# A change to a kernel

A Trainium2 kernel in raw Bass. Each change is traced through the code before it is run; then its result is given, and at the end why.

## The inputs

The reference program's inputs, by name, type and shape:

~~~text
x: float32 [4096, 128]
adj: float32 [4096, 4096]
L0_gnn_W: float32 [128, 256]
L0_gnn_b: float32 [128]
L1_gnn_W: float32 [128, 128]
L1_gnn_b: float32 [128]
L2_gnn_W_msg: float32 [128, 128]
L2_gnn_b_msg: float32 [128]
L2_gnn_W_ih: float32 [384, 128]
L2_gnn_W_hh: float32 [384, 128]
L2_gnn_b_ih: float32 [384]
L2_gnn_b_hh: float32 [384]
L3_gnn_W1: float32 [128, 128]
L3_gnn_b1: float32 [128]
L3_gnn_W2: float32 [128, 128]
L3_gnn_b2: float32 [128]
~~~

## The kernel

This version passes the check below. Parts that the changes do not touch are left out, as marked.

~~~python
import concourse.bass as bass
from concourse import mybir
from collections import namedtuple
from contextlib import ExitStack
P = 128
N = 4096
BLK = 512
TPB = BLK // P
NB = N // BLK
NT = N // P
UK = 2
HALVES = TPB // UK
UNITS = NB * HALVES
SLOTS = 10
STAGED = 6
BANKS = 4
TOPK = 4
GSLOTS = 8
(IDENT, W_SELF, W_NEIGH, W_L1, W_MSG, W_IR, W_IZ, W_IN, W_HR, W_HZ, W_HN, W_LAP1, W_LAP2,
 ROW_L1, ROW_LAP1, ROW_LAP2) = range(16)
(C_L0, C_MSG, C_IR, C_IZ, C_IN, C_HR, C_HZ, C_HN) = range(8)
PACK = 16 * P + 8
Visit = namedtuple("Visit", "n b u feeds split")
Pending = namedtuple("Pending", "us engine p b name")
SPLIT_US, WHOLE_US = 1.38, 1.73
VECTOR_US, VECTOR_ROWS_US, BEHIND_US = 1.22, 6.0, 0.0
LEAD = {"PE": 0, "ACT": 4, "DVE": 3}
CHAIN = {
    0: (("ACT", "move_out", 2.3), ("PE", "natural", 2.5), ("DVE", "degrees", 5.5), ("ACT", "degree_roots", 5.5),
        ("DVE", "residual", 6.0), ("ACT", "roots", 7.0), ("DVE", "normalise", 7.0), ("PE", "h_transposes", 10.0),
        ("ACT", "rectify", 10.5), ("PE", "operand", 11.5), ("ACT", "operand_out", 12.0), ("DVE", "operand_rest", 19.0)),
    1: (("DVE", "add_out", 0.3), ("ACT", "move_out", 0.3), ("PE", "natural", 1.8), ("DVE", "l1_rows", 3.5),
        ("ACT", "squares", 6.0), ("DVE", "square_floor", 7.5), ("ACT", "norms", 8.0), ("DVE", "residual", 9.5),
        ("ACT", "roots", 12.5), ("DVE", "normalise", 12.5), ("PE", "h_transposes", 15.3), ("ACT", "rectify", 17.3),
        ("PE", "operand", 18.0), ("ACT", "operand_out", 19.3), ("DVE", "operand_rest", 19.8)),
    2: (("DVE", "add_out", 0.3), ("ACT", "move_out", 4.5), ("PE", "gates_rz", 5.8), ("ACT", "sigmoids", 9.5),
        ("PE", "gates_n", 10.0), ("DVE", "reset", 12.5), ("ACT", "candidate", 15.5), ("DVE", "update", 15.5),
        ("PE", "natural", 21.2), ("DVE", "residual", 23.8), ("ACT", "roots", 26.0), ("DVE", "normalise", 26.0),
        ("PE", "h_transposes", 28.8), ("ACT", "rectify", 28.8), ("PE", "operand", 31.0),
        ("ACT", "operand_out", 33.5), ("DVE", "operand_rest", 35.0)),
    3: (("DVE", "add_out", 0.3), ("ACT", "move_out", 0.3), ("PE", "natural", 1.8), ("DVE", "lap_rows", 3.0),
        ("PE", "z_transposes", 5.5), ("ACT", "z_out", 6.5), ("ACT", "squares", 7.0), ("DVE", "z_rest", 7.2),
        ("DVE", "square_parts", 9.0), ("PE", "square_row", 11.0), ("ACT", "aug_out", 12.0)),
}
STAGGER = {0: 11.0, 1: 16.0, 2: 14.0, 3: 9.0}
OWN_US = {0: 2.2, 1: 1.9, 2: 7.9, 3: 1.8}
FILL = 6
LAST_US, NEAR_US, NEAR_FIRST = 1.7, 5.4, 8.0
UNITS_A_TILE, UNITS_AHEAD = 2.95, 3
SPLIT_EVERY = 8
class Plan:
    def __init__(self):
        self.visits, self.due = [], {"PE": {}, "ACT": {}, "DVE": {}}
        self.rank, self.spans, self.at_hand = {}, {}, {}
        self.us, self.begun, self.pending = 0.0, 0.0, []
        self.vector_us = 0.0
        left = {(p, b): set(range(NB)) for p in range(4) for b in range(NB)}
        for p in range(4):
            order = list(range(NB)) if p % 2 == 0 else list(range(NB))[::-1]
            newest, early, filled = order[0], 0, 0
            while p and filled < FILL:
                b = order[early]
                early, filled = early + 1, filled + len(left[p, b] - {newest})
                for kb in sorted(left[p, b] - {newest}):
                    self.visit(p, b, kb, left, False)
            for b in order[:early]:
                if newest in left[p, b]:
                    self.visit(p, b, newest, left, False)
                self.finish(p, b)
            for b in order[early:]:
                while left[p, b]:
                    self.visit(p, b, self.next_of(p, b, left), left, p < 3)
                if (p + 1, b, p) in self.spans:
                    self.pending.append(Pending(self.us + (12.0 if p == 2 else 0.3), "ACT", p + 1, b, "part_out"))
                self.finish(p, b)
        self.rows_end = len(self.visits)
        self.place(0.0, flush=True)
        ended = [b * HALVES + half for b in sorted(range(NB), key=lambda b: self.rank[3, b]) for half in range(HALVES)]
        self.beside = {}
        for c in range(28):
            v = self.last_visit(c % 2, ended[c // 2], False)
            at = 8 + c // 3 * 4 + c % 3
            self.beside.setdefault(at if at < NT - 2 else NT - 1, []).append(v)
        for u in ended[:6]:
            self.beside[NT - 1].append(self.last_visit(2, u, False))
        self.search_end = len(self.visits)
        for b in range(2):
            for u in ended[-HALVES:]:
                self.last_visit(b, u, False)
        for b in range(2, NB):
            for u in range(UNITS):
                if b > 2 or u not in ended[:6]:
                    self.last_visit(b, u, u % SPLIT_EVERY == SPLIT_EVERY // 2)
        opened = sorted(self.spans, key=lambda g: (self.spans[g][0], g[0]))
        self.bank = {g: i % BANKS for i, g in enumerate(opened)}
        self.bank_before = {g: opened[i - BANKS] for i, g in enumerate(opened) if i >= BANKS}
        self.near_due = {}
        for t in range(NT):
            at = self.search_end + int((NEAR_FIRST + NEAR_US * t) / LAST_US)
            if t % TPB == TPB - 1:
                at = max(at, self.search_end + 13, self.spans[4, t // TPB, 4][1] + 8)
            self.near_due.setdefault(min(at, len(self.visits)), []).append(t)
        self.split_count, n = {}, 0
        for v in self.visits:
            self.split_count[v.n], n = n, n + v.split
        self.moved, self.added = {}, {}
        for at in sorted(self.due["ACT"]):
            for name, p, b in self.due["ACT"][at]:
                if name in ("move_out", "part_out"):
                    self.moved[name, p, b] = len(self.moved) + 1
        for at in sorted(self.due["DVE"]):
            for name, p, b in self.due["DVE"][at]:
                if name == "add_out":
                    self.added[p, b] = len(self.added) + 1
        for b in range(NB):
            self.moved["move_out", 4, b] = len(self.moved) + 1
    def last_visit(self, b, u, split):
        n = len(self.visits)
        self.visits.append(Visit(n, b, u, (4,), split))
        self.spans.setdefault((4, b, 4), [n, n])[1] = n
        return self.visits[-1]
    def next_of(self, p, b, left):
        now = len(self.visits)
        fresh = [kb for kb in left[p, b] if p == 3 or (p, kb) not in self.rank]
        ready = [kb for kb in left[p, b] if self.at_hand.get((p + 1, kb), now + 1) <= now]
        return min(fresh) if fresh else min(ready, key=lambda kb: self.rank[p, kb]) if ready else \
            min(left[p, b], key=lambda kb: self.rank[p, kb])
    def visit(self, p, b, kb, left, may_share):
        if p and (p, kb) not in self.at_hand:
            self.place(0.0, flush=True)
        share = may_share and kb in left[p + 1, b] and self.at_hand.get((p + 1, kb), 1 << 20) <= len(self.visits)
        feeds = (p, p + 1) if share else (p,)
        for half in range(HALVES):
            n, split = len(self.visits), p > 0 or share
            if p == 0:
                self.vector_us = max(self.vector_us, self.us - 4 * VECTOR_US) + VECTOR_US
                split = split or b > 0 and self.vector_us + VECTOR_US <= self.us + SPLIT_US + BEHIND_US
                self.vector_us += split * VECTOR_US
            self.visits.append(Visit(n, b, kb * HALVES + half, feeds, split))
            for q in feeds:
                self.spans.setdefault((q, b, p), [n, n])[1] = n
            self.us += len(feeds) * SPLIT_US if split else WHOLE_US
            self.place(self.us)
        for q in feeds:
            left[q, b].discard(kb)
    def place(self, until, flush=False):
        now, kept = len(self.visits) - 1, []
        for s in sorted(self.pending):
            if s.us <= until or flush:
                at = now if flush else now + LEAD[s.engine]
                at = max(at, max(self.due[s.engine], default=0))
                self.due[s.engine].setdefault(at, []).append((s.name, s.p, s.b))
                if s.name == "operand_rest":
                    self.at_hand[s.p + 1, s.b] = at + 1
            else:
                kept.append(s)
        self.pending = kept
    def finish(self, p, b):
        self.rank[p, b] = sum(1 for q, _ in self.rank if q == p)
        begin = max(self.us, self.begun + STAGGER[p]) if self.rank[p, b] else self.us
        self.begun = begin
        for engine, name, after in CHAIN[p]:
            if name in ("add_out", "move_out"):
                if p in (0, 2) and name == "move_out" or (name == "add_out") == ((p, b, p - 1) in self.spans):
                    self.pending.append(Pending(self.us + after, engine, p, b, name))
            else:
                self.pending.append(Pending(begin + after, engine, p, b, name))
        self.us += OWN_US[p]
        if p == 0:
            self.vector_us = max(self.vector_us, self.us - 4 * VECTOR_US) + VECTOR_ROWS_US
PLAN = Plan()
class Steps:
    def __init__(self, eng, sem):
        self.eng, self.sem, self.n = eng, sem, 0
    def add(self, ins):
        ins.then_inc(self.sem, 1)
        self.n += 1
    def settle(self):
        self.eng.wait_ge(self.sem, self.n)
def gnn_stack(nc, x_in, at_in, pack_in, scaled_rows, out):
    fp32, bf16, u32, r32 = mybir.dt.float32, mybir.dt.bfloat16, mybir.dt.uint32, mybir.dt.float32r
    ALU, ACT = mybir.AluOpType, mybir.ActivationFunctionType
    ctx = ExitStack()
    with ctx:
        def sb(name, shape, dt=fp32):
            return ctx.enter_context(nc.sbuf_tensor(name, shape, dt))
        def sem(name):
            return ctx.enter_context(nc.semaphore(name))
        place = [(nc.sbuf_base + 31) // 32 * 32]
        def at(name, shape, dt, offset):
            return nc.alloc_sbuf_tensor_at(name, shape, dt, offset=offset)
        def take(name, kib):
            place[0] += kib * 1024
            ctx.enter_context(nc.sbuf_tensor(name, [P, kib * 256], fp32))
            return place[0] - kib * 1024
        even, odd_at, ring_at = take("area_even", 32), take("area_odd", 32), take("area_ring", 4 * SLOTS)
        a_at, b_at, hi_at = take("area_a", 16), take("area_b", 16), take("area_hi", 4 * STAGED)
        sums_at = take("area_sums", 16)
        G_hi = [at("G_even_hi", [P, NB, TPB, P], r32, even), at("G_odd_hi", [P, NB, TPB, P], r32, odd_at)]
        G_lo = [at("G_even_lo", [P, NB, TPB, P], r32, even + 16384),
                at("G_odd_lo", [P, NB, TPB, P], r32, odd_at + 16384)]
        z_lo = at("z_lo", [P, NB, BLK], r32, even)
        scores = [at("scores0", [P, N], fp32, hi_at), at("scores1", [P, N], fp32, even + 16384)]
        near = at("near", [P, TPB, P], fp32, even)
        landing = at("landing", [P, GSLOTS, TOPK, P], fp32, even + 16384)
        ring = at("ring", [P, SLOTS, UK, BLK], fp32, ring_at)
        A_lo = at("A_lo", [P, SLOTS, UK, BLK], r32, ring_at)
        in_a = at("in_a", [P, NB, BLK], fp32, a_at)
        G_last = at("G_last", [P, NB, TPB, P], fp32, a_at)
        in_b = at("in_b", [P, NB, BLK], fp32, b_at)
        z_hi = at("z_hi", [P, NB, BLK], r32, b_at)
        G_first = at("G_first", [P, NB, TPB, P], fp32, b_at)
        X = sb("X", [P, NB, TPB, P])
        A_hi = at("A_hi", [P, STAGED, UK, BLK], r32, hi_at)
        pack = sb("pack", [P, PACK])
        colsum = at("colsum", [P, TPB, BLK], fp32, sums_at)
        sq_aug = at("sq_aug", [P, NB, BLK], r32, sums_at)
        gate_r, new, gate_z, cand = (colsum[:, i, :] for i in range(4))
        rows_T = sb("rows_T", [P, 2, BLK])
        nat = sb("nat", [P, TPB, P])
        folded = nat[:, :, :].rearrange("p t f -> p (t f)")
        hn = sb("hn", [P, TPB, P])
        hTs = sb("hTs", [P, BLK])
        stats = sb("stats", [P, 2, TPB, 6])
        meanvar = sb("meanvar", [P, 2, TPB, 2])
        std = sb("std", [P, 2, TPB])
        rstd = sb("rstd", [P, TPB])
        degree = sb("degree", [P, NB, TPB])
        deg_pair = sb("deg_pair", [P, 2, TPB])
        deg_root = sb("deg_root", [P, 2, TPB])
        inv_root = sb("inv_root", [P, NB, 2, TPB])
        ssum = sb("ssum", [P, TPB])
        norm = sb("norm", [P, TPB])
        neg_sq = sb("neg_sq", [P, NT])
        sq_cols = sb("sq_cols", [P, TPB])
        sq_parts = sb("sq_parts", [P, TPB, 2], r32)
        ones2 = sb("ones2", [P, P], r32)
        ones = sb("ones", [P, 1])
        eps_ln = sb("eps_ln", [P, 1])
        eps_d2 = sb("eps_d2", [P, 1])
        gate_bias = sb("gate_bias", [P, 2])
        warm = sb("warm", [P, 1])
        best = rows_T[:, 0, 0:NT * 8].rearrange("p (t e) -> p t e", e=8)
        best_at = sb("best_at", [P, NT, 8], u32)
        simil = sb("simil", [P, NT, TOPK])
        deg2 = sb("deg2", [P, NT])
        root2 = sb("root2", [P, NT])
        d2inv = sb("d2inv", [P, NT])
        ps = ctx.enter_context(nc.psum_tensor("ps", [P, 8, BLK], fp32))
        TB, GB, AUX = 4, 5, 6
        w = lambda i: pack[:, i * P:(i + 1) * P]
        col = lambda i: pack[:, 16 * P + i:16 * P + i + 1]
        ident = w(IDENT)
        flat = lambda t, b: t[:, b, :, :].rearrange("p t f -> p (t f)")
        wide = lambda t: t[:, :, :].rearrange("p t f -> p (t f)")
        sums_of = lambda p, b: (in_a, in_b, in_b)[p - 1][:, b, :]
        pack_loaded, rest_loaded, consts_set = sem("pack_loaded"), sem("rest_loaded"), sem("consts_set")
        x_loaded = [sem(f"x_loaded{b}") for b in range(NB)]
        at_loaded = [sem(f"at_loaded{s}") for s in range(SLOTS)]
        used, summed = sem("used"), sem("summed")
        upper_ready, lower_ready = sem("upper_ready"), sem("lower_ready")
        moved, added = sem("moved"), sem("added")
        first_ready, firsthi_ready, firstlo_ready = sem("first_ready"), sem("firsthi_ready"), sem("firstlo_ready")
        nat_full = sem("nat_full")
        stats_ready, std_ready, hn_ready = sem("stats_ready"), sem("std_ready"), sem("hn_ready")
        hT_full, hTs_ready, g_full, g_ready = sem("hT_full"), sem("hTs_ready"), sem("g_full"), sem("g_ready")
        ghi_ready = sem("ghi_ready")
        raw_full, raw_ready = sem("raw_full"), sem("raw_ready")
        colsum_ready, degree_full = sem("colsum_ready"), sem("degree_full")
        pair_ready, root_ready, inv_ready = sem("pair_ready"), sem("root_ready"), sem("inv_ready")
        v_ready, ss_ready, ssmax_ready, norm_ready = sem("v_ready"), sem("ss_ready"), sem("ssmax_ready"), sem("norm_ready")
        rz_full, rz_ready, n_full, t_ready, n_ready, u_ready = (
            sem("rz_full"), sem("rz_ready"), sem("n_full"), sem("t_ready"), sem("n_ready"), sem("u_ready"))
        z_ready, zT_full, zhi_ready, zlo_ready = sem("z_ready"), sem("zT_full"), sem("zhi_ready"), sem("zlo_ready")
        sqparts_ready, sqrow_full, aug_ready = sem("sqparts_ready"), sem("sqrow_full"), sem("aug_ready")
        ones_cleared, aug_cleared, part_full, evicted, scanned = (
            sem("ones_cleared"), sem("aug_cleared"), sem("part_full"), sem("evicted"), sem("scanned"))
        clamp_ready, dist_ready, simil_ready, deg2_ready, root2_ready = (
            sem("clamp_ready"), sem("dist_ready"), sem("simil_ready"), sem("deg2_ready"), sem("root2_ready"))
        last_ready, lasthi_ready, lastlo_ready = sem("last_ready"), sem("lasthi_ready"), sem("lastlo_ready")
        zss_ready, negsq_ready = sem("zss_ready"), sem("negsq_ready")
        d2_ready, scaled_ready = sem("d2_ready"), sem("scaled_ready")
        rows_stored = sem("rows_stored")
        gathered = [sem(f"gathered{s}") for s in range(GSLOTS)]
        weighted, x_final, out_stored = sem("weighted"), sem("x_final"), sem("out_stored")
        bias_ready, dve_step = sem("bias_ready"), sem("dve_step")
        rank = PLAN.rank
        nth = lambda p, b: NB * p + rank[p, b] + 1
        nth_h = lambda p, b: NB * (p + 1) + rank[p, b] + 1
        nth_in = lambda p, b: rank[p, b] + 1
        in_order = lambda p: sorted(range(NB), key=lambda b: rank[p, b])
        loaded_value = lambda n: 16 * (n // SLOTS + 1)
        row_end = lambda p, b: PLAN.spans[p, b, p][1] + 1
        slot_of = lambda v: PLAN.split_count[v.n] % STAGED
        seek_blocks = in_order(3)
        seek = [TPB * b + n for b in seek_blocks for n in range(TPB)]
        columns = [sorted(seek_blocks[2 * q:2 * q + 2]) for q in range(4)]
        free = [k for k in range(2 * BANKS) if k not in (PLAN.bank[4, 0, 4], PLAN.bank[4, 1, 4])]
        score_banks = (free[0:2], (AUX, AUX + 1), (TB, GB))
        first_hn = (hn, nat)
# ... lines 301 to 304 left out
            def load_x(b):
                sp.dma_start(X[:, b, :, :], x_in[:, b, :, :]).then_inc(x_loaded[b], 16)
            def load_unit(v):
                s = v.n % SLOTS
                if v.n >= SLOTS:
                    sp.wait_ge(used, v.n - SLOTS + 1)
                    if v.n - SLOTS < NB * UNITS:
                        sp.wait_ge(summed, v.n - SLOTS + 1)
                sp.dma_start(ring[:, s, :, :], at_in[v.b, v.u, :, :, :]).then_inc(at_loaded[s], 16)
            def send(b):
                sp.wait_ge(x_final, b + 1)
                sp.dma_start(out[b, :, :, :], X[:, b, :, :]).then_inc(out_stored, 16)
# ... lines 317 to 331 left out
        def _(pe):
# ... lines 333 to 346 left out
            def operand_of(v, q, p):
                kb = v.u // HALVES
                if q == 0 and v.split:
                    pe.wait_ge(firstlo_ready, NB)
                elif q == 0:
                    pe.wait_ge(first_ready, kb + 1)
                elif q < 4:
                    pe.wait_ge(g_ready, nth_h(q - 1, kb) - NB)
                else:
                    pe.wait_ge(lastlo_ready if v.split else last_ready, nth_in(3, kb))
            def visit(v):
# ... lines 358 to 367 left out
                for q in v.feeds:
                    acc, odd = ps[:, PLAN.bank[q, v.b, p], :], 1 if q == 4 else q % 2
                    first, last = PLAN.spans[q, v.b, p]
                    for k in range(UK):
# ... lines 372 to 378 left out
                        else:
                            G = G_first if q == 0 else G_last
# ... lines 381 to 413 left out
            def h_transposes(p, b):
                pe.wait_ge(hn_ready, nth_h(p, b))
                for n in range(TPB):
                    last = nc.tensor.transpose(ps[:, TB, n * P:(n + 1) * P], hn[:, n, :], ident)
                last.then_inc(hT_full, 1)
            def first_transposes(b):
                pe.wait_ge(hn_ready, b + 1)
                if b >= 2:
                    pe.wait_ge(hTs_ready, b - 1)
                for n in range(TPB):
                    last = nc.tensor.transpose(ps[:, first_hT[b % 2], n * P:(n + 1) * P],
                                               first_hn[b % 2][:, n, :], ident)
                last.then_inc(hT_full, 1)
            def first_operand(b):
                pe.wait_ge(hTs_ready, b + 1)
                if b >= 2:
                    pe.wait_ge(first_ready, b - 1)
                for n in range(TPB):
                    last = mm(ps[:, first_G[b % 2], n * P:(n + 1) * P],
                              in_a[:, b, n * P:(n + 1) * P], w(W_NEIGH), start=True, stop=True)
                last.then_inc(g_full, 1)
# ... lines 435 to 450 left out
            def degree_sums(b):
                pe.wait_ge(colsum_ready, nth_in(0, b))
                if rank[0, b]:
                    pe.wait_ge(pair_ready, rank[0, b])
                else:
                    pe.wait_ge(hTs_ready, NB)
                for n in range(TPB):
                    last = mm(ps[:, AUX, n:n + 1], folded[:, n * P:(n + 1) * P], ones[:, :],
                              start=True, stop=True)
                last.then_inc(degree_full, 1)
            def gates_rz(b):
                pe.wait_ge(moved, PLAN.moved["move_out", 2, b])
                if rank[2, b]:
                    pe.wait_ge(t_ready, rank[2, b])
                else:
                    pe.wait_ge(pair_ready, NB)
                for n, (wi, wh) in enumerate(((W_IR, W_HR), (W_IZ, W_HZ))):
                    mm(ps[:, AUX + n, :], w(wi), sums_of(2, b), start=True, stop=False)
                    last = mm(ps[:, AUX + n, :], w(wh), in_a[:, b, :], start=False, stop=True)
                last.then_inc(rz_full, 1)
            def gates_n(b):
                pe.wait_ge(rz_ready, nth_in(2, b))
                mm(ps[:, AUX, :], w(W_IN), sums_of(2, b), start=True, stop=True)
                mm(ps[:, AUX + 1, :], w(W_HN), in_a[:, b, :], start=True, stop=True).then_inc(n_full, 1)
            def z_transposes(b):
                pe.wait_ge(z_ready, nth_in(3, b))
                for n in range(TPB):
                    last = nc.tensor.transpose(ps[:, TB, n * P:(n + 1) * P], nat[:, n, :], ident)
                last.then_inc(zT_full, 1)
            def square_row(b):
                pe.wait_ge(sqparts_ready, nth_in(3, b))
                if rank[3, b]:
                    pe.wait_ge(aug_ready, rank[3, b])
                else:
                    pe.wait_ge(g_ready, 3 * NB)
                for n in range(TPB):
                    last = mm(ps[0:2, GB, n * P:(n + 1) * P], sq_parts[:, n, :].bitcast(fp32), ident,
                              start=True, stop=True)
                last.then_inc(sqrow_full, 1)
# ... lines 490 to 524 left out
            def pair_columns(i, q):
                n, at_row = 4 * i + q, seek[i] % TPB * P
                if n >= len(score_banks):
                    pe.wait_ge(evicted, n - len(score_banks) + 1)
                hi, lo = (z[:, seek[i] // TPB, at_row:at_row + P] for z in (z_hi, z_lo))
                for bank, c in zip(score_banks[n % len(score_banks)], columns[q]):
                    mm(ps[:, bank, :], ones2[:, :], sq_aug[:, c, :], start=True, stop=False)
                    mm(ps[:, bank, :], hi, z_hi[:, c, :], start=False, stop=False)
                    mm(ps[:, bank, :], hi, z_lo[:, c, :], start=False, stop=False)
                    last = mm(ps[:, bank, :], lo, z_hi[:, c, :], start=False, stop=True)
                last.then_inc(part_full, 1)
            def first_columns(q):
                done = NB if q > 1 else max(nth_in(3, c) for c in columns[q])
                pe.wait_ge(aug_ready, done)
                pe.wait_ge(zlo_ready, done)
                pair_columns(0, q)
# ... lines 541 to 548 left out
            first_columns(3)
            for i in range(1, NT):
                for q in range(4):
                    pair_columns(i, q)
                for v in PLAN.beside.get(i, ()):
                    if v.b == 2:
                        pe.wait_ge(evicted, 4 * NT)
                    visit(v)
            for v in PLAN.visits[PLAN.search_end:]:
# ... lines 558 to 564 left out
        def _(act):
            def f(out_ap, in_ap, func, **k):
                return nc.scalar.activation(out_ap, in_ap, func, **k)
# ... lines 568 to 589 left out
            def part_out(p, b):
                act.wait_ge(used, PLAN.spans[p, b, p - 1][1] + 1)
                if p == 3:
                    act.wait_ge(n_full, nth_in(2, b))
                f(sums_of(p, b), ps[:, PLAN.bank[p, b, p - 1], :], ACT.Copy).then_inc(moved, 1)
            def roots(h, odd=0):
                act.wait_ge(stats_ready, h + 1)
                f(std[:, odd, :], meanvar[:, odd, :, 1], ACT.Sqrt, bias=eps_ln[:, :]).then_inc(std_ready, 1)
            def rectify(p, b):
                act.wait_ge(hT_full, nth_h(p, b))
                if p == 1:
                    f(in_a[:, b, :], ps[:, TB, :], ACT.Relu)
                act.wait_ge(g_full, nth_h(p, b) - 1)
                if p == 2 and rank[p, b]:
                    act.wait_ge(raw_full, rank[p, b])
                f(hTs[:, :], ps[:, TB, :], ACT.Relu).then_inc(hTs_ready, 1)
# ... lines 606 to 619 left out
            def degree_roots(b):
                act.wait_ge(pair_ready, nth_in(0, b))
                f(deg_root[:, :, :], deg_pair[:, :, :], ACT.Sqrt).then_inc(root_ready, 1)
# ... lines 623 to 637 left out
            def norms(b):
                act.wait_ge(ssmax_ready, nth_in(1, b))
                f(norm[:, :], ssum[:, :], ACT.Sqrt).then_inc(norm_ready, 1)
            def sigmoids(b):
                act.wait_ge(rz_full, nth_in(2, b))
                if rank[2, b]:
                    act.wait_ge(u_ready, rank[2, b])
                else:
                    act.wait_ge(bias_ready, 1)
                f(gate_r, ps[:, AUX, :], ACT.Sigmoid, bias=gate_bias[:, 0:1])
                f(gate_z, ps[:, AUX + 1, :], ACT.Sigmoid, bias=gate_bias[:, 1:2]).then_inc(rz_ready, 1)
            def candidate(b):
                act.wait_ge(t_ready, nth_in(2, b))
                f(new, cand, ACT.Tanh, bias=col(C_IN)).then_inc(n_ready, 1)
            def z_out(b):
                act.wait_ge(zT_full, nth_in(3, b))
                f(z_hi[:, b, :], ps[:, TB, :], ACT.Copy).then_inc(zhi_ready, 1)
            def aug_out(b):
                act.wait_ge(sqrow_full, nth_in(3, b))
                act.wait_ge(aug_cleared, 1)
                f(sq_aug[0:2, b, :], ps[0:2, GB, :], ACT.Copy).then_inc(aug_ready, 1)
            def scale_neighbours(t):
                slot = landing[:, t % GSLOTS, :, :]
                act.wait_ge(gathered[t % GSLOTS], 16 * TOPK * (t // GSLOTS + 1))
                for r in range(TOPK):
                    last = f(slot[:, r, :], slot[:, r, :], ACT.Copy, scale=simil[:, t, r:r + 1])
                last.then_inc(scaled_ready, 1)
            def upper(v):
                s = v.n % SLOTS
                act.wait_ge(at_loaded[s], loaded_value(v.n))
                if v in STAGED_BEFORE:
                    act.wait_ge(used, STAGED_BEFORE[v].n + 1)
                f(A_hi[:, slot_of(v), :, :], ring[:, s, :, :], ACT.Copy).then_inc(upper_ready, 1)
# ... lines 671 to 679 left out
                elif name == "operand_out":
                    operand_out(p, b)
                elif name == "degree_roots":
                    degree_roots(b)
                elif name == "squares":
                    squares(p, b)
                elif name == "norms":
                    norms(b)
                elif name == "sigmoids":
                    sigmoids(b)
                elif name == "candidate":
                    candidate(b)
                elif name == "z_out":
                    z_out(b)
                else:
                    aug_out(b)
            def first_rectify(b):
                act.wait_ge(hT_full, b + 1)
                f(in_a[:, b, :], ps[:, first_hT[b % 2], :], ACT.Relu).then_inc(hTs_ready, 1)
            def first_operand_out(b):
                act.wait_ge(g_full, b + 1)
                f(flat(G_first, b), ps[:, first_G[b % 2], :], ACT.Copy).then_inc(first_ready, 1)
            act.wait_ge(consts_set, 1)
            f(warm[:, :], ones[:, :], ACT.Sqrt)
            roots(0)
            for b in range(NB):
                if b + 1 < NB:
                    roots(b + 1, (b + 1) % 2)
                first_rectify(b)
                first_operand_out(b)
            for b in range(NB):
                act.wait_ge(first_ready, b + 1)
                f(flat(G_hi[0], b), flat(G_first, b), ACT.Copy).then_inc(firsthi_ready, 1)
            act.wait_ge(rest_loaded, 16)
            last_row = seek_blocks[-1]
            for v in PLAN.visits[:PLAN.rows_end]:
                if v.split:
                    upper(v)
                for name, p, b in PLAN.due["ACT"].get(v.n, ()):
                    step(name, p, b)
            for n in sorted(n for n in PLAN.due["ACT"] if n >= PLAN.rows_end):
                for name, p, b in PLAN.due["ACT"][n]:
                    step(name, p, b)
            def pair_out(i):
                t = seek[i]
                if i >= 2:
                    act.wait_ge(scanned, i - 1)
                for q in range(4):
                    act.wait_ge(part_full, 4 * i + q + 1)
                    (bank, next_bank), at_col = score_banks[(4 * i + q) % len(score_banks)], columns[q][0] * BLK
                    f(scores[i % 2][:, at_col:at_col + 2 * BLK], ps[:, bank:next_bank + 1:next_bank - bank, :].rearrange("p c n -> p (c n)"),
                      ACT.Identity, scale=2.0, bias=neg_sq[:, t:t + 1]).then_inc(evicted, 1)
            def similarity(m):
                rows = simil[:, TPB * seek_blocks[m]:TPB * (seek_blocks[m] + 1), :]
                act.wait_ge(clamp_ready, m + 1)
                f(rows, rows, ACT.Sqrt, scale=-1.0, bias=eps_d2[:, :]).then_inc(dist_ready, 1)
                act.wait_ge(dist_ready, m + 1)
                f(rows, rows, ACT.Exp, scale=-0.5).then_inc(simil_ready, 1)
            def new_roots(m):
                rows = slice(TPB * seek_blocks[m], TPB * (seek_blocks[m] + 1))
                act.wait_ge(deg2_ready, m + 1)
                f(root2[:, rows], deg2[:, rows], ACT.Sqrt).then_inc(root2_ready, 1)
            def scale_last(m):
                b = seek_blocks[m]
                act.wait_ge(d2_ready, m + 1)
                for n in range(TPB):
                    last = f(G_last[:, b, n, :], G_last[:, b, n, :], ACT.Copy,
                             scale=d2inv[:, TPB * b + n:TPB * b + n + 1])
                last.then_inc(last_ready, 1)
                act.wait_ge(last_ready, m + 1)
                f(flat(G_hi[1], b), flat(G_last, b), ACT.Copy).then_inc(lasthi_ready, 1)
            act.wait_ge(negsq_ready, 1)
            for m in range(NB - 1):
                for k in range(TPB):
                    if k == 0:
                        act.wait_ge(negsq_ready, m + 1)
                    pair_out(TPB * m + k)
                    if k == 0 and m:
                        similarity(m - 1)
                    elif k == 1 and m:
                        new_roots(m - 1)
                    elif k == 2 and m:
                        scale_last(m - 1)
            m = NB - 1
            act.wait_ge(negsq_ready, NB)
            pair_out(TPB * m)
            similarity(m - 1)
            pair_out(TPB * m + 1)
            new_roots(m - 1)
            pair_out(TPB * m + 2)
            pair_out(TPB * m + 3)
            scale_last(m - 1)
            similarity(m)
            new_roots(m)
            scale_last(m)
            for v in PLAN.visits[PLAN.search_end:]:
                if v.split:
                    upper(v)
                if v.n - PLAN.search_end in (6, 10):
                    move_out(4, (v.n - PLAN.search_end) // 4 - 1)
                elif v.b > 2 and v.u == 3:
                    move_out(4, v.b - 1)
                for t in PLAN.near_due.get(v.n, ()):
                    scale_neighbours(t)
            move_out(4, NB - 1)
            for t in PLAN.near_due.get(len(PLAN.visits), ()):
                scale_neighbours(t)
        @block.vector
        def _(dve):
            v_ = nc.vector
            own = Steps(dve, dve_step)
            def statistics(h, b, odd=0):
                for n in range(TPB):
                    last = v_.bn_stats(stats[:, odd, n, :], X[:, b, n, :])
                own.add(last)
                own.settle()
                for n in range(TPB):
                    last = v_.bn_aggr(meanvar[:, odd, n, :], stats[:, odd, n, :])
                last.then_inc(stats_ready, 1)
            def normalise(h, b, odd=0, rows=hn, ahead=1):
                dve.wait_ge(std_ready, h + 1)
                own.add(v_.reciprocal(rstd[:, :], std[:, odd, :]))
                own.settle()
                if h >= ahead:
                    dve.wait_ge(hT_full, h + 1 - ahead)
                for n in range(TPB):
                    last = v_.tensor_scalar(rows[:, n, :], X[:, b, n, :], meanvar[:, odd, n, 0:1],
                                            rstd[:, n:n + 1], ALU.subtract, ALU.mult)
                last.then_inc(hn_ready, 1)
            def operand_rest(p, b):
                odd = (p + 1) % 2
                dve.wait_ge(ghi_ready, nth_in(p, b) + NB * p)
                if p == 1:
                    last = v_.tensor_tensor(flat(G_lo[odd], b), ps[:, GB, :], flat(G_hi[odd], b).bitcast(fp32),
                                            ALU.subtract)
                else:
                    for n in range(TPB):
                        last = v_.scalar_tensor_tensor(
                            G_lo[odd][:, b, n, :], ps[:, GB, n * P:(n + 1) * P],
                            inv_root[:, b, 1 if p == 0 else 0, n:n + 1],
                            G_hi[odd][:, b, n, :].bitcast(fp32), ALU.mult, ALU.subtract)
                last.then_inc(g_ready, 1)
            def add_unit(v):
                s, j = v.n % SLOTS, v.n % UNITS
                dve.wait_ge(at_loaded[s], loaded_value(v.n))
                half = colsum[:, j % 2 * UK:j % 2 * UK + UK, :]
                if j < 2:
                    if v.b and j == 0:
                        dve.wait_ge(colsum_ready, v.b)
                    ins = v_.tensor_copy(half, ring[:, s, :, :])
                else:
                    dve.wait_ge(summed, v.n - 1)
                    ins = v_.tensor_tensor(half, half, ring[:, s, :, :], ALU.add)
                ins.then_inc(summed, 1)
            def fold(b):
                dve.wait_ge(summed, UNITS * (b + 1))
                own.add(v_.tensor_tensor(colsum[:, 0:2, :], colsum[:, 0:2, :], colsum[:, 2:4, :], ALU.add))
                own.settle()
                if b == 0:
                    dve.wait_ge(hT_full, NB)
                else:
                    dve.wait_ge(degree_full, b)
                v_.tensor_tensor(folded, colsum[:, 0, :], colsum[:, 1, :], ALU.add).then_inc(colsum_ready, 1)
            def degrees(b):
                dve.wait_ge(degree_full, nth_in(0, b))
                if rank[0, b]:
                    dve.wait_ge(root_ready, rank[0, b])
                v_.tensor_copy(degree[:, b, :], ps[:, AUX, 0:TPB])
                v_.tensor_copy(deg_pair[:, 0, :], ps[:, AUX, 0:TPB])
                v_.tensor_scalar(deg_pair[:, 1, :], ps[:, AUX, 0:TPB], 1.0, None, ALU.add).then_inc(pair_ready, 1)
            def add_out(p, b):
                dve.wait_ge(used, row_end(p, b))
                dve.wait_ge(moved, PLAN.moved["part_out", p, b])
                v_.tensor_tensor(sums_of(p, b), sums_of(p, b), ps[:, PLAN.bank[p, b, p], :],
                                 ALU.add).then_inc(added, 1)
            def residual(p, b):
                if p == 0:
                    dve.wait_ge(root_ready, nth_in(0, b))
                    v_.reciprocal(inv_root[:, b, :, :], deg_root[:, :, :]).then_inc(inv_ready, 1)
                if p == 1:
                    dve.wait_ge(norm_ready, nth_in(1, b))
                    own.add(v_.reciprocal(rstd[:, :], norm[:, :]))
                    own.settle()
                    for n in range(TPB):
                        last = v_.scalar_tensor_tensor(X[:, b, n, :], nat[:, n, :], rstd[:, n:n + 1], X[:, b, n, :],
                                                       ALU.mult, ALU.add)
                    own.add(last)
                else:
                    dve.wait_ge(nat_full, nth(p, b))
                    own.add(v_.tensor_tensor(flat(X, b), flat(X, b), ps[:, TB, :], ALU.add))
                own.settle()
                statistics(nth_h(p, b) - 1, b)
            def l1_rows(b):
                dve.wait_ge(nat_full, nth(1, b))
                own.add(v_.tensor_tensor(wide(nat), flat(G_lo[1], b).bitcast(fp32), ps[:, TB, :], ALU.add))
                own.settle()
                own.add(v_.tensor_tensor(wide(nat), wide(nat), flat(G_hi[1], b).bitcast(fp32), ALU.add))
                own.settle()
                for n in range(TPB):
                    last = v_.scalar_tensor_tensor(nat[:, n, :], nat[:, n, :], inv_root[:, b, 1, n:n + 1],
                                                   w(ROW_L1), ALU.mult, ALU.add)
                last.then_inc(v_ready, 1)
            def square_floor(b):
                dve.wait_ge(ss_ready, nth_in(1, b))
                v_.tensor_scalar(ssum[:, :], ssum[:, :], 1e-24, None, ALU.max).then_inc(ssmax_ready, 1)
            def reset(b):
                dve.wait_ge(n_full, nth_in(2, b))
                own.add(v_.scalar_tensor_tensor(cand, ps[:, AUX + 1, :], col(C_HN), gate_r, ALU.add, ALU.mult))
                own.settle()
                v_.tensor_tensor(cand, cand, ps[:, AUX, :], ALU.add).then_inc(t_ready, 1)
            def update(b):
                dve.wait_ge(n_ready, nth_in(2, b))
                own.add(v_.tensor_tensor(cand, in_a[:, b, :], new, ALU.subtract))
                own.settle()
                own.add(v_.tensor_tensor(cand, cand, gate_z, ALU.mult))
                own.settle()
                v_.tensor_tensor(cand, cand, new, ALU.add).then_inc(u_ready, 1)
            def lap_rows(b):
                dve.wait_ge(nat_full, nth(3, b))
                if rank[3, b]:
                    dve.wait_ge(zss_ready, rank[3, b])
                    dve.wait_ge(zT_full, rank[3, b])
                for n in range(TPB):
                    last = v_.scalar_tensor_tensor(nat[:, n, :], ps[:, TB, n * P:(n + 1) * P],
                                                   inv_root[:, b, 0, n:n + 1], w(ROW_LAP1), ALU.mult, ALU.add)
                own.add(last)
                own.settle()
                v_.scalar_tensor_tensor(wide(nat), wide(nat), 0.1, wide(nat), ALU.mult, ALU.max).then_inc(z_ready, 1)
            def z_rest(b):
                dve.wait_ge(zhi_ready, nth_in(3, b))
                v_.tensor_tensor(z_lo[:, b, :], ps[:, TB, :], z_hi[:, b, :].bitcast(fp32),
                                 ALU.subtract).then_inc(zlo_ready, 1)
            def square_parts(b):
                dve.wait_ge(zss_ready, nth_in(3, b))
                if rank[3, b]:
                    dve.wait_ge(sqrow_full, rank[3, b])
                v_.tensor_scalar(neg_sq[:, TPB * b:TPB * (b + 1)], sq_cols[:, :], -1.0, None,
                                 ALU.mult).then_inc(negsq_ready, 1)
                own.add(v_.tensor_scalar(sq_parts[:, :, 0], sq_cols[:, :], -0.5, None, ALU.mult))
                own.settle()
                v_.scalar_tensor_tensor(sq_parts[:, :, 1], sq_cols[:, :], -0.5, sq_parts[:, :, 0].bitcast(fp32),
                                        ALU.mult, ALU.subtract).then_inc(sqparts_ready, 1)
            def lower(v):
                s, count = v.n % SLOTS, PLAN.split_count[v.n]
                dve.wait_ge(upper_ready, count + 1)
                v_.tensor_tensor(A_lo[:, s, :, :], ring[:, s, :, :], A_hi[:, slot_of(v), :, :].bitcast(fp32),
                                 ALU.subtract).then_inc(lower_ready, 1)
# ... lines 927 to 951 left out
            def first_rows(b):
                if b + 1 < NB:
                    dve.wait_ge(x_loaded[b + 1], 16)
                    statistics(b + 1, b + 1, (b + 1) % 2)
                normalise(b, b, b % 2, first_hn[b % 2], 2)
            dve.wait_ge(x_loaded[0], 16)
            statistics(0, 0)
            normalise(0, 0, 0, first_hn[0], 2)
            dve.wait_ge(x_loaded[1], 16)
            statistics(1, 1, 1)
            first_rows(1)
            for v in PLAN.visits[:UNITS]:
                add_unit(v)
                if v.u % 2 == 0 and v.u // 2 + 2 < NB:
                    first_rows(v.u // 2 + 2)
            fold(0)
            for b in range(NB):
                dve.wait_ge(firsthi_ready, b + 1)
                v_.tensor_tensor(flat(G_lo[0], b), flat(G_first, b), flat(G_hi[0], b).bitcast(fp32),
                                 ALU.subtract).then_inc(firstlo_ready, 1)
            dve.wait_ge(rest_loaded, 16)
            v_.tensor_tensor(gate_bias[:, :], pack[:, 16 * P + C_IR:16 * P + C_IR + 2],
                             pack[:, 16 * P + C_HR:16 * P + C_HR + 2], ALU.add).then_inc(bias_ready, 1)
            for v in PLAN.visits[:UNITS]:
                for name, p, b in PLAN.due["DVE"].get(v.n, ()):
                    step(name, p, b)
            for v in PLAN.visits[UNITS:PLAN.rows_end]:
                if v.feeds[0] == 0:
                    add_unit(v)
                if v.split:
                    lower(v)
                if v.feeds[0] == 0 and v.n % UNITS == UNITS - 1:
                    fold(v.b)
                for name, p, b in PLAN.due["DVE"].get(v.n, ()):
                    step(name, p, b)
            for n in sorted(n for n in PLAN.due["DVE"] if n >= PLAN.rows_end):
                for name, p, b in PLAN.due["DVE"][n]:
                    step(name, p, b)
            def scan_values(i):
                dve.wait_ge(evicted, 4 * i + 4)
                own.add(v_.max(best[:, seek[i], :], scores[i % 2][:, :]))
            def scan_places(i):
                own.settle()
                v_.max_index(best_at[:, seek[i], :], best[:, seek[i], :], scores[i % 2][:, :]).then_inc(scanned, 1)
            def scan(i):
                scan_values(i)
                scan_places(i)
            def clamp(m):
                b = seek_blocks[m]
                own.settle()
                v_.tensor_scalar(simil[:, TPB * b:TPB * (b + 1), :], best[:, TPB * b:TPB * (b + 1), 0:TOPK],
                                 0.0, None, ALU.min).then_inc(clamp_ready, 1)
            def new_degrees(m):
                b = seek_blocks[m]
                rows = slice(TPB * b, TPB * (b + 1))
                dve.wait_ge(simil_ready, m + 1)
                own.add(v_.reduce_sum(deg2[:, rows], simil[:, rows, :], axis=mybir.AxisListType.X))
                own.settle()
                v_.tensor_tensor(deg2[:, rows], deg2[:, rows], degree[:, b, :], ALU.add).then_inc(deg2_ready, 1)
            def new_inverse(m):
                rows = slice(TPB * seek_blocks[m], TPB * (seek_blocks[m] + 1))
                dve.wait_ge(root2_ready, m + 1)
                v_.reciprocal(d2inv[:, rows], root2[:, rows]).then_inc(d2_ready, 1)
            def last_rest(m):
                b = seek_blocks[m]
                dve.wait_ge(lasthi_ready, m + 1)
                v_.tensor_tensor(flat(G_lo[1], b), flat(G_last, b), flat(G_hi[1], b).bitcast(fp32),
                                 ALU.subtract).then_inc(lastlo_ready, 1)
            def weigh(t):
                k = t % TPB
                dve.wait_ge(scaled_ready, t + 1)
                slot = landing[:, t % GSLOTS, :, :]
                own.add(v_.tensor_tensor(slot[:, 0:2, :], slot[:, 0:2, :], slot[:, 2:4, :], ALU.add))
                own.settle()
                v_.tensor_tensor(near[:, k, :], slot[:, 0, :], slot[:, 1, :], ALU.add).then_inc(weighted, 1)
            def last_rows(b):
                dve.wait_ge(weighted, TPB * b + TPB)
                dve.wait_ge(nat_full, 4 * NB + b + 1)
                own.add(v_.tensor_tensor(wide(nat), wide(near), ps[:, TB + b % BANKS, :], ALU.add))
                own.settle()
                for n in range(TPB):
                    t = TPB * b + n
                    last = v_.scalar_tensor_tensor(nat[:, n, :], nat[:, n, :], d2inv[:, t:t + 1], w(ROW_LAP2),
                                                   ALU.mult, ALU.add)
                own.add(last)
                own.settle()
                v_.tensor_tensor(flat(X, b), flat(X, b), wide(nat), ALU.add).then_inc(x_final, 1)
            for i in range(NT - 2):
                scan(i)
                if i % TPB == TPB - 1:
                    clamp(i // TPB)
                elif i >= TPB and i % TPB == 0:
                    new_degrees(i // TPB - 1)
                elif i >= TPB and i % TPB == 1:
                    new_inverse(i // TPB - 1)
                elif i >= TPB:
                    last_rest(i // TPB - 1)
            m = NB - 1
            scan_values(NT - 2)
            scan_values(NT - 1)
            clamp(m)
            scan_places(NT - 2)
            new_degrees(m)
            scan_places(NT - 1)
            new_inverse(m)
            last_rest(m - 1)
            last_rest(m)
            for v in PLAN.visits[PLAN.search_end:]:
                if v.split:
                    lower(v)
                for t in PLAN.near_due.get(v.n, ()):
                    weigh(t)
                    if t % TPB == TPB - 1:
                        last_rows(t // TPB)
            for t in PLAN.near_due.get(len(PLAN.visits), ()):
                weigh(t)
                if t % TPB == TPB - 1:
                    last_rows(t // TPB)
        @block.gpsimd
        def _(pool):
            g = nc.gpsimd
            g.memset(ones2[:, :].bitcast(fp32), 0.0).then_inc(ones_cleared, 1)
            pool.wait_ge(ones_cleared, 1)
            g.memset(ones2[0:2, :].bitcast(fp32), 1.0)
            g.memset(ones[:, :], 1.0)
            g.memset(eps_ln[:, :], 1e-5)
            g.memset(eps_d2[:, :], 1e-10).then_inc(consts_set, 1)
            pool.wait_ge(u_ready, NB)
            pool.wait_ge(nat_full, 3 * NB)
            g.memset(sq_aug[:, :, :].bitcast(fp32), 0.0).then_inc(aug_cleared, 1)
            rows_of = scaled_rows.rearrange("(b t p) f -> b p t f", t=TPB, p=P)
            for m, b in enumerate(seek_blocks):
                pool.wait_ge(last_ready, m + 1)
                pool.dma_start(rows_of[b], G_last[:, b, :, :]).then_inc(rows_stored, 16)
            pool.wait_ge(rows_stored, 16 * NB)
            pool.wait_ge(scanned, NT)
            for t in range(NT):
                k = t % GSLOTS
                if t >= GSLOTS:
                    pool.wait_ge(weighted, t - GSLOTS + 1)
                if t >= 2:
                    pool.wait_ge(used, min(PLAN.search_end + int(UNITS_A_TILE * t) - UNITS_AHEAD, len(PLAN.visits)))
                for r in range(TOPK):
                    pool.indirect_dma_start(
                        out=landing[:, k, r, :], out_offset=None, in_=scaled_rows,
                        in_offset=bass.IndirectOffsetOnAxis(ap=best_at[:, t, r:r + 1], axis=0),
                    ).then_inc(gathered[k], 16)
_STAGED = [v for v in PLAN.visits if v.split]
STAGED_BEFORE = {v: _STAGED[i - STAGED] for i, v in enumerate(_STAGED) if i >= STAGED}
def kernel(**inputs):
    import numpy as np
    import concourse.bacc as bacc
    from concourse.bass_utils import run_bass_kernel_spmd
    fp32 = mybir.dt.float32
    get = lambda n: np.asarray(inputs[n])
    x = np.ascontiguousarray(get("x").reshape(NB, TPB, P, P).transpose(2, 0, 1, 3))
    at = np.ascontiguousarray(get("adj").reshape(NB, BLK, UNITS, UK, P).transpose(0, 2, 4, 3, 1))
    w0, w1, wm = get("L0_gnn_W"), get("L1_gnn_W"), get("L2_gnn_W_msg")
    wi, wh = get("L2_gnn_W_ih"), get("L2_gnn_W_hh")
    bi, bh = get("L2_gnn_b_ih").reshape(3, P), get("L2_gnn_b_hh").reshape(3, P)
    mats = [np.eye(P, dtype=np.float32), w0[:, :P].T, w0[:, P:].T, w1.T, wm.T]
    mats += [wi[g * P:(g + 1) * P].T for g in range(3)] + [wh[g * P:(g + 1) * P].T for g in range(3)]
    mats += [get("L3_gnn_W1"), get("L3_gnn_W2")]
    mats += [np.broadcast_to(get(n), (P, P)) for n in ("L1_gnn_b", "L3_gnn_b1", "L3_gnn_b2")]
    cols = [get("L0_gnn_b"), get("L2_gnn_b_msg"), bi[0], bi[1], bi[2], bh[0], bh[1], bh[2]]
    pack = np.ascontiguousarray(np.concatenate(mats + [c.reshape(P, 1) for c in cols], axis=1))
    nc = bacc.Bacc("TRN2", target_bir_lowering=False, num_devices=1, dynamic_dma_scratch_size=8192)
    arrays = {"x_rows": x, "adj_t": at, "packed": pack}
    aps = [nc.dram_tensor(n, a.shape, fp32, kind="ExternalInput").ap() for n, a in arrays.items()]
    scaled_rows = nc.dram_tensor("scaled_rows", (N, P), fp32, kind="Internal").ap()
    out = nc.dram_tensor("out_rows", (NB, P, TPB, P), fp32, kind="ExternalOutput").ap()
    gnn_stack(nc, *aps, scaled_rows, out)
    r = run_bass_kernel_spmd(nc, [arrays], core_ids=[0])
    got = r.results[0]["out_rows"]
    return np.ascontiguousarray(got.transpose(0, 2, 1, 3)).reshape(N, P)
~~~

## The check

Each version is built for the chip and then run in the instruction-level simulator with its race detector on. The run must end, and the outputs must be finite and agree with the reference within bounds. A version can fail by a data race, a semaphore race, a deadlock, NaN or inf, wrong values, a read of memory that it has not written, or a refusal by the build. The simulator fills memory that was never written with NaN and refuses most reads of bytes that still belong to an earlier tile.

## Change 1, to the kernel above

~~~diff
--- before.py
+++ after.py
@@ -45,9 +45,9 @@
 STAGGER = {0: 11.0, 1: 16.0, 2: 14.0, 3: 9.0}
 OWN_US = {0: 2.2, 1: 1.9, 2: 7.9, 3: 1.8}
 FILL = 6
-LAST_US, NEAR_US, NEAR_FIRST = 1.7, 5.4, 8.0
-UNITS_A_TILE, UNITS_AHEAD = 2.95, 3
-SPLIT_EVERY = 8
+LAST_US, NEAR_US, NEAR_FIRST = 1.7, 5.3, 3.0
+UNITS_A_TILE, UNITS_AHEAD = 3.0, 10
+SPLIT_EVERY = 4
 class Plan:
     def __init__(self):
         self.visits, self.due = [], {"PE": {}, "ACT": {}, "DVE": {}}
@@ -1050,10 +1050,10 @@
             scan_values(NT - 2)
             scan_values(NT - 1)
             clamp(m)
+            new_degrees(m)
+            new_inverse(m)
             scan_places(NT - 2)
-            new_degrees(m)
             scan_places(NT - 1)
-            new_inverse(m)
             last_rest(m - 1)
             last_rest(m)
             for v in PLAN.visits[PLAN.search_end:]:
@@ -1084,9 +1084,9 @@
                 pool.wait_ge(last_ready, m + 1)
                 pool.dma_start(rows_of[b], G_last[:, b, :, :]).then_inc(rows_stored, 16)
             pool.wait_ge(rows_stored, 16 * NB)
-            pool.wait_ge(scanned, NT)
             for t in range(NT):
                 k = t % GSLOTS
+                pool.wait_ge(scanned, seek.index(t) + 1)
                 if t >= GSLOTS:
                     pool.wait_ge(weighted, t - GSLOTS + 1)
                 if t >= 2:
~~~

### Trace

1. The diff, in order.
 - Constants: `NEAR_US, NEAR_FIRST` become 5.3, 3.0, which moves `near_due`. `UNITS_A_TILE, UNITS_AHEAD` become 3.0, 10, the `used` gate of the gathers. `SPLIT_EVERY` becomes 4, so more final visits are split and use `A_hi`, `upper_ready`, `lower_ready`.
 - Vector tail: `new_degrees(m)` and `new_inverse(m)` move ahead of both `scan_places`, touching `deg2`, `d2inv`, `deg2_ready`, `d2_ready`, `scores`.
 - Pool: `wait_ge(scanned, NT)` becomes `wait_ge(scanned, seek.index(t) + 1)` for each tile, gating writes to `landing`.

2. Does the new `near_due` hang? t=0,1,2 fall at `search_end`+1, +4, +8. t=3 is raised to +13, and t=4 is at +14. Gather t asks for `used` of `search_end`+3t-10: -4 for t=2, +2 for t=4, +20 for t=10, where `near_due` is +32. The last visit is +93; t=31 asks for +83. Each gate lies behind the visit at which ACT waits on `gathered`. For t>=8 the gate `weighted, t - 7` names a `weigh` eight tiles earlier. No cycle appears; the pass-4 `natural` is partly left out and is not judged.

3. `SPLIT_EVERY = 4`: units with u % 4 == 2 split, and `split_count`, `slot_of` and `STAGED_BEFORE` are all derived from the same `split` flags. The counts therefore stay consistent. The split operand waits on `lastlo_ready`, given by `last_rest`, which the vector queue issues before any final `lower`.

4. Does the vector move deadlock? `new_degrees(7)` waits `simil_ready` 8. ACT reaches `similarity(7)` after `pair_out(31)`, which needs `scanned` 30, given by `scan(29)`, and after `scale_last(6)`, which needs `d2_ready` 7, given by `new_inverse(6)` at i=29. `clamp(7)` is already issued. `new_inverse(7)` waits `root2_ready` 8, from `new_roots(7)`, needing `deg2_ready` 8. All available, so the chain runs.

5. What did the old order supply besides values? `d2_ready` 8 used to come after both index scans on the vector queue; now it precedes them. `scale_last(7)` waits only `d2_ready` 8, gives `last_ready` 8, and the pool stores follow. So `rows_stored` 128 no longer implies that `max_index` 30 and 31 are done.

6. Who then protects `scores[1]`? It is `at("scores1", [P, N], fp32, even + 16384)`, 16 KiB. `landing` is at `even + 16384` too, 8*4*128*4 = 16384 bytes: the same bytes. Scan 31 is odd, so `max_index` of i=31 reads all of `scores[1]`.

7. Gather values of the new wait. Pass 3 walks blocks 7 to 0 and finishes them in that order, so `seek` begins 28, 29, 30, 31, 24 and ends 0, 1, 2, 3. `seek.index(0)` is 28, so t=0 waits `scanned` 29; t=1 waits 30; t=2 waits 31; t=3 waits 32. `best_at` of each tile is indeed written by then. But 29 and 30 are reached by `scan(28)` and `scan(29)`, before the tail at all.

8. Other waits on gather t=0: `rows_stored` only (t<8, t<2). Chain: `new_inverse(7)` → `scale_last(7)` → store → gather into `landing[:, 0]`, the first 2 KiB of `scores[1]`. Meanwhile the vector queue issues `scan_places(30)`, then `scan_places(31)`, which reads those 2 KiB. No semaphore joins them. For t=2 the `used` gate is `search_end`-4, and PE needs `evicted` and `last_ready` there, but not `scanned`; `scanned` 31 still precedes the end of scan 31. Only t=3 onwards is ordered after it. The time also overlaps plausibly: each index scan streams 4096 elements at 0.96 GHz, over 4 µs, and the Trainium skill's DMA page puts the fixed cost of a DMA near 2 µs.

9. Is `scores[0]` safe? It shares `hi_at` with `A_hi`: slots 0 to 3 of 4 KiB each. After `scale_last(7)` ACT runs `upper(v)`, which waits `at_loaded` and the `used` of a split visit six back; the first ones name visits of the row passes. Neither implies `scanned` 31. So `upper` in slots 0 to 3 is also unordered with `max_index` of i=30. This is a second exposure of the same kind.

10. Weighing: steps 2 to 4 show no hang, and operands and shapes are unchanged. Steps 8 and 9 leave two write-against-read pairs unordered on every schedule; a race detector should meet the `landing` or `A_hi` write against a running `max_index`. Wrong neighbour indices could follow, but the race comes first. The forecast is a data race.

Verdict before the run: it fails with a data race (chance of passing: 3 in 100).

### Result

The version read memory that it had not written, or went out of bounds.

~~~text
RuntimeError: Attempt to read data for sbuf tensor scores1_55 (id: 19) accessed memory that's potentially conflicting with
  - landing_57 (line 191, 
~~~

## Trying a fix

Steps 6 to 8 found it: the read of scores1_55 (id: 19) meets landing_57, the aliased landing; the message is cut after "line 191,". Swapping near and landing keeps early gathers; one ACT wait on scanned orders near's writes and mends step 9's A_hi exposure.

~~~diff
--- before.py
+++ after.py
@@ -202,6 +202,6 @@
         z_lo = at("z_lo", [P, NB, BLK], r32, even)
         scores = [at("scores0", [P, N], fp32, hi_at), at("scores1", [P, N], fp32, even + 16384)]
-        near = at("near", [P, TPB, P], fp32, even)
-        landing = at("landing", [P, GSLOTS, TOPK, P], fp32, even + 16384)
+        near = at("near", [P, TPB, P], fp32, even + 16384)
+        landing = at("landing", [P, GSLOTS, TOPK, P], fp32, even)
         ring = at("ring", [P, SLOTS, UK, BLK], fp32, ring_at)
         A_lo = at("A_lo", [P, SLOTS, UK, BLK], r32, ring_at)
@@ -773,4 +773,5 @@
             new_roots(m)
             scale_last(m)
+            act.wait_ge(scanned, NT)
             for v in PLAN.visits[PLAN.search_end:]:
                 if v.split:
~~~

The landing now covers z_lo: rows_stored 128 follows scale_last(7), hence part_full 128 and the last z_lo read. The near write follows scaled_ready, which ACT gives only after scanned 32. The same wait holds back upper and move_out. It cannot deadlock, since both scan_places need nothing later from ACT. Space is unchanged. A left-out user of even, or the left-out final natural steps against near_due, remains the risk; success looks likely. Chance of passing: 85 in 100.

The patched version passed the check.

The run confirms that the early gathers pass once `landing` lies over `z_lo`; nothing was run on a chip. The patch cures the fault and keeps the change's per-tile waits. It gives up some overlap: `scale_neighbours` of tiles 0 to 2, due before the first split visit's `upper` or soon after it, also waits for `scanned` 32. Restoring the pool's wait would mend `landing` too, but lose the early gathers. No run tested either hunk alone.

## Why change 1 failed

The stated check decides the case: most reads of bytes that another tile now holds are refused, and this one was. The `max_index` of i=31 is the only read of `scores1` in the printed code left to refuse, since the earlier odd scans and the `max` of i=31 have finished. The original `scanned, NT` wait protected these bytes. A chip could be harmed: the DMA can overwrite scores while `max_index` streams them, giving wrong indices (not run).

The trace in hindsight. Step 8 found the true pair. Step 10 went wrong: "the race comes first". It assumed that the race detector speaks before the check on who holds the bytes. Step 6 had shown two differently named tensors on the same bytes, so a refused read deserved weight against a data race on the printed text.

Step 9 overstates its exposure. After `search_end` the first split visit is +6 (b=2, u=2), and the next is +10. Between them ACT runs `scale_neighbours(2)` at +8, which needs gather 2 and so `scanned` 31. In the failing version, of the `upper` calls only that of +6 is unordered with `max_index` of i=30, and it overlaps `scores[0]` only if its slot is 0 to 3, which was not counted. The patched version lacks that exposure, since `act.wait_ge(scanned, NT)` stands before the loop.

To carry over. When a change loosens a wait or moves an increment ahead of a read, list every tensor whose bytes overlap the bytes read and check who may write there before the read ends. Where such a pair has two names, weigh the simulator's refusal of the read alongside a race report.
